# A change to a kernel

A Trainium2 kernel in raw Bass. Each change is traced through the code before it is run; then its result is given, and at the end why.

## The inputs

From the reference program:

~~~python
kernel_name = 'mk_cond_resid_d4_seqx_r4_8ca259'
~~~

The reference program's inputs, by name, type and shape:

~~~text
x: float32 [64, 64, 512]
itok_B_0_3: int32 [64]
itok_B_0_6: int32 [64]
itok_B_0_7: int32 [64]
itok_B_1_198: int32 [64]
L0_cond_W_base: float32 [512, 512]
L0_cond_Wt: float32 [512, 512]
L0_cond_A: float32 [4, 16, 512]
L0_cond_B_w: float32 [4, 512, 16]
L0_cond_Wp: float32 [512, 512]
L0_cond_scaling: float32 [4]
L1_cond_W: float32 [512, 512]
L1_cond_A: float32 [8, 16, 512]
L1_cond_Bm: float32 [8, 512, 16]
L1_cond_scalings: float32 [8]
L2_cond_weights: float32 [8, 64, 64]
L3_cond_weights: float32 [200, 64, 64]
~~~

## The kernel

This version passes the check below. Parts that the changes do not touch are left out, as marked.

~~~python
from contextlib import ExitStack
import concourse.bass as bass
from concourse import mybir
ALU = mybir.AluOpType
ACT = mybir.ActivationFunctionType
F32 = mybir.dt.float32
F32R = mybir.dt.float32r
I32 = mybir.dt.int32
PART = 128
BATCH = 64
SEQ = 64
D = 512
RANK = 16
E0 = 4
E1 = 8
E2 = 8
E3 = 200
KC = D // PART
PAIRS = BATCH * SEQ // PART
QUAD = 4
QUADS = PAIRS // QUAD
R0 = E0 * RANK
R1 = E1 * RANK
EF = E0 * E1
ZR = 4 * RANK
def wait(eng, sem, value):
    if not isinstance(value, int) or value > 0:
        eng.wait_ge(sem, value)
def build(nc, x, e0_ids, e1_ids, e2_ids, e3_ids, w_base, w_t, a0, b0, w_p, s0, w1, a1, b1, s1, w2, w3, out):
    ctx = ExitStack()
    with ctx:
        def sb(name, shape, dt=F32, of=ctx):
            return of.enter_context(nc.sbuf_tensor(name, shape, dt))
        def sem(name):
            return ctx.enter_context(nc.semaphore(name))
        v_table = nc.dram_tensor("v_table", [R0 + R1, 2 * D], F32, kind="Internal").ap()
        ident = sb("ident", [PART, PART])
# ... lines 38 to 48 left out
        first = ExitStack()
# ... lines 50 to 54 left out
        wb_sb = sb("wb_sb", [PART, KC, D], of=second)
        wt_sb = sb("wt_sb", [PART, KC, D], of=second)
        second.close()
        u_sel = [sb(f"u_sel{n}", [PART, KC, 2, ZR // 2]) for n in range(2)]
        v_sel = [sb(f"v_sel{u}", [PART, 2, D], F32R) for u in range(QUAD)]
        third = ExitStack()
        wpT = sb("wpT", [PART, 2, KC, D], F32R, of=third)
        third.close()
        o_sb = sb("o_sb", [PART, QUAD, D])
        yy = [sb(f"yy{u}", [PART, KC, 2, PART], F32R) for u in range(QUAD)]
        wt = sb("wt", [PART, 2, KC, D], F32R)
        wb = sb("wb", [PART, 2, KC, D], F32R)
        g1 = sb("g1", [PART, 2, KC, D], F32R)
# ... lines 68 to 92 left out
        p_now = sb("p_now", [PART, QUAD, SEQ])
        w2_sel = sb("w2_sel", [PART, QUAD, SEQ])
        w3_now = sb("w3_now", [PART, QUAD, SEQ])
        x_raw = sb("x_raw", [PART, QUAD, D])
        z = sb("z", [PART, 2, PART], F32R)
        z_half = sb("z_half", [ZR, 2, SEQ])
        z_sum = sb("z_sum", [ZR, 2, SEQ])
        y_all = [sb(f"y_all{n}", [PART, KC, PART]) for n in range(2)]
        y_ps = ctx.enter_context(nc.psum_tensor("y_ps", [PART, 2, D], F32))
        o_ps = [ctx.enter_context(nc.psum_tensor(f"o_ps{n}", [PART, D], F32)) for n in range(2)]
        z_ps = ctx.enter_context(nc.psum_tensor("z_ps", [PART, D], F32))
        p_ps = ctx.enter_context(nc.psum_tensor("p_ps", [PART, D], F32))
        spare_ps = [ctx.enter_context(nc.psum_tensor(f"spare_ps{n}", [PART, D], F32)) for n in range(2)]
        bank = [y_ps[:, 0, :], p_ps[:, :], y_ps[:, 1, :], spare_ps[0][:, :],
                o_ps[0][:, :], o_ps[1][:, :], z_ps[:, :], spare_ps[1][:, :]]
        ones_set = sem("ones_set")
        ident_set = sem("ident_set")
        ident2_set = sem("ident2_set")
# ... lines 111 to 122 left out
        w3_plus = sem("w3_plus")
        setup_ps = sem("setup_ps")
        setup_act = sem("setup_act")
        setup_dve = sem("setup_dve")
# ... lines 127 to 130 left out
        x_in = [sem(f"x_in{h}") for h in range(2)]
        y_done, yh_set, yl_set = sem("y_done"), sem("yh_set"), sem("yl_set")
        z_halved, z_summed = sem("z_halved"), sem("z_summed")
        yf_set = sem("yf_set")
        u_placed = sem("u_placed")
        z_done, zh_set, zl_set = sem("z_done"), sem("zh_set"), sem("zl_set")
        v_in = [sem(f"v_in{u}") for u in range(QUAD)]
        v_twice = sem("v_twice")
        o_done, o_set = sem("o_done"), sem("o_set")
# ... lines 140 to 143 left out
        ORDER = {"g1_0": 0, "g1_1": 1, "g1_2": 2, "g1_3": 3, "wpT_0": 0, "wpT_1": 1, "wpT_2": 2, "wpT_3": 3,
                 "a1T": 0, "w2T": 1, "a0T": 2, "v0": 3, "v0T": 0, "v1": 1, "gu1T": 2, "cross": 3,
                 "v0g1": 0, "u0T": 1, "gu1": 0, "u0": 3, "up_0": 0, "up_1": 3, "up_2": 2, "up_3": 1,
                 "g01_0": 6, "g01_1": 4, "g01_2": 5, "g01_3": 7}
        ACT_STEPS = ["g1_0", "wb_high_0", "g1_1", "wb_high_1", "g1_2", "g1_3", "b0_high", "wb_high_2", "wb_high_3",
                     "wpT_0", "wpT_1", "wpT_2", "wpT_3", "a1T", "a0T", "wt_high", "v0", "v0T", "v1", "v1_high",
                     "gu1T", "cross_high", "v0g1", "u0T", "gu1", "u0",
                     "g01_0", "g01_1", "g01_2", "g01_3"]
        DVE_STEPS = ["g1_0", "wb_low_0", "g1_1", "wb_low_1", "g1_2", "g1_3", "b0_low", "wb_low_2", "wb_low_3",
# ... lines 153 to 156 left out
        ACT_DONE = {name: n + 1 for n, name in enumerate(ACT_STEPS)}
        DVE_DONE = {name: n + 1 for n, name in enumerate(DVE_STEPS)}
        place = {name: n for n, name in enumerate(ORDER)}
        def y_of(u):
            return y_ps[:, :, D // 2 * (u % 2):D // 2 * (u % 2) + D // 2].rearrange("p b (k t) -> p b k t", k=KC)
        def z_of(rows):
            return z_ps[rows, 0:2 * SEQ].rearrange("p (n t) -> p n t", n=2)
        def next_half(i, h):
            return i + (h + 1) // 2, (h + 1) % 2
        def bank_of(name):
            return bank[ORDER[name]]
        block = ctx.enter_context(nc.Block())
        @block.sync
        def _(sp):
# ... lines 171 to 173 left out
            def load_wb(k):
                sp.dma_start(wb_sb[:, k, :], wb_rows[:, k, :]).then_inc(wb_in[k], 16)
# ... lines 176 to 190 left out
            def load(i, h):
                wait(sp, y_done, QUAD * (i - 1) + 2 * h + 2)
                sp.dma_start(x_raw[:, 2 * h:2 * h + 2, :],
                             x_rows[:, bass.ds(QUAD * i + 2 * h, 2), :]).then_inc(x_in[h], 16)
            def store_last(u):
                sp.wait_ge(o_set, QUAD * (QUADS - 1) + u + 1)
                sp.dma_start(out_rows[:, PAIRS - QUAD + u, :], o_sb[:, u, :]).then_inc(o_out[u // 2], 16)
            def store(i, h):
                sp.wait_ge(o_set, QUAD * i + 2 * h + 2)
                sp.dma_start(out_rows[:, bass.ds(QUAD * i + 2 * h, 2), :],
                             o_sb[:, 2 * h:2 * h + 2, :]).then_inc(o_out[h], 16)
            for h in range(2):
                load(0, h)
            def fetch_v(i, u):
                wait(sp, o_done, QUAD * (i - 1) + u + 1)
                code = sp.value_load(ef_code[0:1, bass.ds(QUAD * i + u, 1)], min_val=0, max_val=(E0 * E1) ** 2 - 1)
                for b in range(2):
                    e = (code >> (5 * b)) & (E0 - 1)
                    f = (code >> (5 * b + 2)) & (E1 - 1)
                    for part, row in ((0, e * RANK), (1, f * RANK + R0)):
                        to = 32 * b + 16 * part
                        sp.dma_start(v_sel[u][to:to + RANK, :, :].rearrange("p h d -> p (h d)").bitcast(F32),
                                     v_table[bass.ds(row, RANK), :]).then_inc(v_in[u], 16)
            sp.wait_ge(setup_dve, DVE_DONE["v1_low"])
            sp.dma_start(v_table[R0:, :],
                         v1_parts[:, :, :].rearrange("p h d -> p (h d)").bitcast(F32)).then_inc(table_out, 16)
            sp.wait_ge(setup_dve, DVE_DONE["v0g1"])
            sp.dma_start(v_table[0:R0, :],
                         v0g1_parts[:, :, :].rearrange("p h d -> p (h d)").bitcast(F32)).then_inc(table_out, 16)
            sp.wait_ge(table_out, 32)
            sp.wait_ge(zero_set, 1 + QUAD)
            sp.wait_ge(code_set, 1)
            for u in range(QUAD):
                fetch_v(0, u)
            def half(i, h, loads=True):
                if loads:
                    load(i + 1 + h, 1 - h)
                for u in range(2 * h, 2 * h + 2):
                    fetch_v(i + 1, u)
                store(i, h)
            load(1, 0)
            for h in range(2):
                half(0, h)
            with sp.Fori(1, QUADS - 2) as i:
                for h in range(2):
                    half(i, h)
            for h in range(2):
                half(QUADS - 2, h, h == 0)
            for u in range(QUAD):
                store_last(u)
            for h in range(2):
                sp.wait_ge(o_out[h], 16 * (QUADS - 1) + 32)
        @block.gpsimd
        def _(pool):
            nc.gpsimd.memset(ident[:, :], 0.0).then_inc(ones_set, 1)
            nc.gpsimd.iota(lane[:, :], pattern=[[0, PAIRS]], base=0, channel_multiplier=1).then_inc(iota_set, 1)
            nc.gpsimd.memset(owner[:, :], 1.0).then_inc(ones_set, 1)
# ... lines 248 to 255 left out
            def gather_w3(pairs):
                for j in pairs:
                    pool.indirect_dma_start(
                        out=w3_all[:, j, :], out_offset=None, in_=w3_flat,
                        in_offset=bass.IndirectOffsetOnAxis(ap=w3_rows[:, j:j + 1], axis=0)
                    ).then_inc(w3_in[min(j // QUAD, 2)], 16)
            def place_u(i, u):
                code = pool.value_load(ef_code[0:1, bass.ds(QUAD * i + u, 1)], min_val=0, max_val=(E0 * E1) ** 2 - 1)
                for b in range(2):
                    for part, e in ((0, (code >> (5 * b)) & (E0 - 1)), (1, ((code >> (5 * b)) & (EF - 1)) + E0)):
                        nc.gpsimd.tensor_copy(
                            u_sel[u % 2][:, :, b, RANK * part:RANK * part + RANK],
                            u_tab[:, :, bass.ds(e, 1), :].rearrange("p k a r -> p k (a r)")
                        ).then_inc(u_placed, 1)
            def plus_wb(k):
                pool.wait_ge(wb_in[k], 16)
                blk = wb_sb[:, k, PART * k:PART * k + PART]
                nc.gpsimd.tensor_tensor(blk, blk, ident[:, :], ALU.add).then_inc(wb_plus, 1)
            for c in range(KC):
                pool.wait_ge(w1_in[c], 16)
                blk = w1_sb[:, c, PART * c:PART * c + PART]
                nc.gpsimd.tensor_tensor(blk, blk, ident[:, :], ALU.add).then_inc(w1_plus, 1)
# ... lines 278 to 287 left out
            gather_w3(range(QUAD, 2 * QUAD))
            pool.wait_ge(wt_split, 1)
            pool.wait_ge(setup_dve, DVE_DONE["wb_low_3"])
            for t in v_sel:
                nc.gpsimd.memset(t[:, 1, :].bitcast(F32), 0.0).then_inc(zero_set, 1)
            pool.wait_ge(code_set, 1)
            pool.wait_ge(setup_act, ACT_DONE["u0"])
            pool.wait_ge(setup_dve, DVE_DONE["up_3"])
            for u in range(2):
                place_u(0, u)
            for i in range(QUADS):
                for h in range(2):
                    to, part = next_half(i, h)
                    if to < QUADS:
                        pool.wait_ge(z_done, 2 * i + h + 1)
                        for u in range(2 * part, 2 * part + 2):
                            place_u(to, u)
                    if h == 0 and i < QUADS - 2:
                        pool.wait_ge(w3_plus, i + 2)
                        gather_w3(range(QUAD * (i + 2), QUAD * (i + 3)))
        @block.scalar
        def _(act):
            def read(name, dst, src):
                act.wait_ge(setup_ps, place[name] + 1)
                nc.scalar.activation(dst, src, ACT.Copy).then_inc(setup_act, 1)
            def high(dst, src):
                nc.scalar.activation(dst, src, ACT.Copy).then_inc(setup_act, 1)
            sc = nc.scalar
            sc.dma_start(s0_sb[:, :], s0.partition_broadcast(PART)).then_inc(b0_in, 16)
# ... lines 317 to 319 left out
            def high_wb(k):
                act.wait_ge(wb_plus, k + 1)
                high(wb[:, 0, k, :], wb_sb[:, k, :])
            def read_g1(k):
                read(f"g1_{k}", g1[:, 0, k, :], bank_of(f"g1_{k}"))
# ... lines 325 to 346 left out
            read("gu1T", gu1T[:, :], bank_of("gu1T"))
            act.wait_ge(setup_dve, DVE_DONE["cross"])
            high(cross[:, 0, :], cross_all[:, :, :, :].rearrange("p f e r -> p (f e r)"))
            read("v0g1", v0g1_parts[:, 0, :], bank_of("v0g1")[0:R0, :])
            read("u0T", u0T[0:R0, :], bank_of("u0T")[0:R0, :])
            read("gu1", gu1[:, :, :, :].rearrange("p k f r -> p (k f r)"), bank_of("gu1"))
            def high_y(i, u):
                act.wait_ge(yf_set, QUAD * i + u + 1)
                wait(act, o_done, QUAD * (i - 1) + u + 1)
                nc.scalar.activation(yy[u][:, :, 0, :], y_all[u % 2][:, :, :], ACT.Copy).then_inc(yh_set, 1)
            def copy_p(i):
                act.wait_ge(p_done, 2 * QUAD * (i + 1))
                wait(act, y_done, QUAD * i)
                nc.scalar.activation(p_now[:, :, :], p_ps[:, 0:QUAD * SEQ].rearrange("p (n d) -> p n d", d=SEQ),
                                     ACT.Copy).then_inc(p_set, 1)
            def double_v(i, u):
                act.wait_ge(v_in[u], 64 * (i + 1))
                wait(act, o_done, QUAD * (i - 1) + u + 1)
                nc.scalar.activation(v_sel[u][ZR:, 0, :], v_sel[u][0:ZR, 0, :].bitcast(F32),
                                     ACT.Copy).then_inc(v_twice, 1)
            def copy_out(i, u):
                act.wait_ge(o_done, QUAD * i + u + 1)
                wait(act, o_out[u // 2], 16 * i)
                nc.scalar.activation(o_sb[:, u, :], o_ps[u % 2][:, :], ACT.Copy).then_inc(o_set, 1)
            def half(i, h, last=False):
                to, part = next_half(i, h)
                more = not (last and h == 1)
                act.wait_ge(z_done, 2 * i + h + 1)
                wait(act, z_summed, 2 * i + h)
                nc.scalar.activation(z_half[:, :, :], z_of(slice(ZR, PART)), ACT.Copy).then_inc(z_halved, 1)
                act.wait_ge(z_summed, 2 * i + h + 1)
                wait(act, o_done, QUAD * i + 2 * h)
                for b in range(2):
                    rows, toks = slice(ZR // 2 * b, ZR // 2 * b + ZR // 2), slice(SEQ * b, SEQ * b + SEQ)
                    nc.scalar.activation(z[rows, :, toks], z_sum[rows, :, :], ACT.Copy).then_inc(zh_set, 1)
                if more:
                    for u in range(2 * part, 2 * part + 2):
                        high_y(to, u)
                if h == 0 and not last:
                    copy_p(i + 1)
                copy_out(i, 2 * h)
                if more:
                    for u in range(2 * part, 2 * part + 2):
                        double_v(to, u)
                copy_out(i, 2 * h + 1)
            read("u0", u_tab[:, :, 0:E0, :].rearrange("p k e r -> p k (e r)"),
                 bank_of("u0")[:, 0:KC * R0].rearrange("p (k r) -> p k r", k=KC))
            act.wait_ge(zero_set, 1)
            copy_p(0)
            for t in range(KC):
                read(f"g01_{t}", g01[:, 0, t, :], bank_of(f"g01_{t}"))
            act.wait_ge(zero_set, 1 + QUAD)
            for u in range(2):
                high_y(0, u)
            for u in range(2):
                double_v(0, u)
            for h in range(2):
                half(0, h)
            with act.Fori(1, QUADS - 1) as i:
                for h in range(2):
                    half(i, h)
            for h in range(2):
                half(QUADS - 1, h, last=True)
        @block.vector
        def _(dve):
            def link(ins):
                steps[0] += 1
                ins.then_inc(code_step, 1)
                dve.wait_ge(code_step, steps[0])
            steps = [0]
            def find_w3_rows():
# ... lines 418 to 428 left out
            def scale(n, b_in, b_sb, b_by, s_sb):
                dve.wait_ge(b_in, 32)
                nc.vector.tensor_tensor(b_by[:, :, :, :].rearrange("p s e r -> p e s r"), b_sb[:, :, :, :],
                                        s_sb[:, :].unsqueeze(2).unsqueeze(3).to_broadcast([PART, n, KC, RANK]),
                                        ALU.mult).then_inc(b_scaled, 1)
            def read(name, dst, src, in1, op):
                dve.wait_ge(setup_ps, place[name] + 1)
                nc.vector.tensor_tensor(dst, src, in1, op).then_inc(setup_dve, 1)
            def low(dst, src, high, ready):
                dve.wait_ge(setup_act, ACT_DONE[ready])
                nc.vector.tensor_tensor(dst, src, high.bitcast(F32), ALU.subtract).then_inc(setup_dve, 1)
            def read_low(name, dst, src, high):
                dve.wait_ge(setup_act, ACT_DONE[name])
                read(name, dst, src, high.bitcast(F32), ALU.subtract)
            def low_wb(k):
                low(wb[:, 1, k, :], wb_sb[:, k, :], wb[:, 0, k, :], f"wb_high_{k}")
            def low_g1(k):
                read_low(f"g1_{k}", g1[:, 1, k, :], bank_of(f"g1_{k}"), g1[:, 0, k, :])
# ... lines 447 to 490 left out
            low(v1_parts[:, 1, :], v1[:, :], v1_parts[:, 0, :], "v1_high")
            dve.wait_ge(ident2_set, 5)
            read("cross", cross_all[:, :, :, :],
                 bank_of("cross")[:, 0:R1].rearrange("p (f r) -> p f r", r=RANK)
                 .unsqueeze(2).to_broadcast([PART, E1, E0, RANK]),
                 owner0[:, :].unsqueeze(1).unsqueeze(3).to_broadcast([PART, E1, E0, RANK]), ALU.mult)
            low(cross[:, 1, :], cross_all[:, :, :, :].rearrange("p f e r -> p (f e r)"), cross[:, 0, :], "cross_high")
            def copy_y(i, u):
                dve.wait_ge(y_done, QUAD * i + u // 2 * 2 + 2)
                wait(dve, z_done, 2 * i + u // 2)
                wait(dve, yh_set, QUAD * i + u - 1)
                nc.vector.tensor_copy(y_all[u % 2][:, :, :].rearrange("p k (b t) -> p b k t", b=2),
                                      y_of(u)).then_inc(yf_set, 1)
            def low_y(i, u):
                dve.wait_ge(yh_set, QUAD * i + u + 1)
                wait(dve, o_done, QUAD * (i - 1) + u + 1)
                nc.vector.tensor_tensor(yy[u][:, :, 1, :], y_all[u % 2][:, :, :],
                                        yy[u][:, :, 0, :].bitcast(F32), ALU.subtract).then_inc(yl_set, 1)
            def sum_z(i, h):
                dve.wait_ge(z_halved, 2 * i + h + 1)
                wait(dve, zh_set, 2 * (2 * i + h))
                nc.vector.tensor_tensor(z_sum[:, :, :], z_of(slice(0, ZR)), z_half[:, :, :],
                                        ALU.add).then_inc(z_summed, 1)
            def low_z(i, h):
                dve.wait_ge(zh_set, 2 * (2 * i + h + 1))
                for b in range(2):
                    rows, toks = slice(ZR // 2 * b, ZR // 2 * b + ZR // 2), slice(SEQ * b, SEQ * b + SEQ)
                    nc.vector.tensor_tensor(z[ZR + ZR // 2 * b:ZR + ZR // 2 * (b + 1), :, toks], z_sum[rows, :, :],
                                            z[rows, :, toks].bitcast(F32), ALU.subtract).then_inc(zl_set, 1)
            def add_w3(i):
                if isinstance(i, int) and i < 2:
                    dve.wait_ge(w3_in[i], 16 * QUAD)
                else:
                    dve.wait_ge(w3_in[2], 16 * QUAD * (i - 1))
                wait(dve, p_done, 2 * QUAD * i)
                nc.vector.tensor_tensor(w3_now[:, :, :], w3_all[:, bass.ds(QUAD * i, QUAD), :], ident2[:, :].unsqueeze(1).to_broadcast([PART, QUAD, SEQ]),
                                        ALU.add).then_inc(w3_plus, 1)
            def load_g(i):
                return dve.value_load(g_code[0:1, bass.ds(i, 1)], min_val=0, max_val=E2 ** (2 * QUAD) - 1)
            def place_w2(i):
                wait(dve, p_done, 2 * QUAD * i)
                code = load_g(i)
                for u in range(QUAD):
                    for b in range(2):
                        g = (code >> (3 * (2 * u + b))) & (E2 - 1)
                        rows = slice(SEQ * b, SEQ * b + SEQ)
                        nc.vector.tensor_copy(w2_sel[rows, u, :],
                                              w2T[rows, bass.ds(g, 1), :].rearrange("p a c -> p (a c)")
                                              ).then_inc(w2_placed, 1)
            def half(i, h, ahead=True, more=True):
                to, part = next_half(i, h)
                sum_z(i, h)
                low_z(i, h)
                if more:
                    for u in range(2 * part, 2 * part + 2):
                        copy_y(to, u)
                    for u in range(2 * part, 2 * part + 2):
                        low_y(to, u)
                if h == 1 and ahead:
                    add_w3(i + 2)
                    place_w2(i + 2)
            add_w3(0)
            dve.wait_ge(setup_dve, DVE_DONE["w2T"])
            dve.wait_ge(code_set, 1)
            place_w2(0)
            read_low("v0g1", v0g1_parts[:, 1, :], bank_of("v0g1")[0:R0, :], v0g1_parts[:, 0, :])
            read_low("u0T", u0T[R0:, :], bank_of("u0T")[0:R0, :], u0T[0:R0, :])
            dve.wait_ge(setup_act, ACT_DONE["gu1"])
            for k in range(KC):
                read(f"up_{k}", u_tab[:, k, E0:, :].rearrange("p (f e) r -> p f e r", f=E1),
                     bank_of(f"up_{k}").rearrange("p (f e r) -> p f e r", f=E1, e=E0),
                     gu1[:, k, :, :].unsqueeze(2).to_broadcast([PART, E1, E0, RANK]), ALU.add)
            for t in range(KC):
                read_low(f"g01_{t}", g01[:, 1, t, :], bank_of(f"g01_{t}"), g01[:, 0, t, :])
            for u in range(2):
                copy_y(0, u)
            for u in range(2):
                low_y(0, u)
            sum_z(0, 0)
            low_z(0, 0)
            add_w3(1)
            place_w2(1)
            for u in range(2, QUAD):
                copy_y(0, u)
            for u in range(2, QUAD):
                low_y(0, u)
            half(0, 1)
            with dve.Fori(1, QUADS - 2) as i:
                for h in range(2):
                    half(i, h)
            for h in range(2):
                half(QUADS - 2, h, ahead=False)
            for h in range(2):
                half(QUADS - 1, h, ahead=False, more=h == 0)
        @block.tensor
        def _(pe):
            def free_bank(name):
                last = None
                for before in list(ORDER)[:place[name]]:
                    if ORDER[before] == ORDER[name]:
                        last = before
                if last in ACT_DONE:
                    pe.wait_ge(setup_act, ACT_DONE[last])
                if last in DVE_DONE:
                    pe.wait_ge(setup_dve, DVE_DONE[last])
            def mm(dst, lhsT, rhs, start, stop):
                return nc.tensor.matmul(dst, lhsT, rhs, start=start, stop=stop)
            def product(dst, lhsT, rhs, chunks=KC):
                for k in range(chunks):
                    for a, b in ((0, 0), (0, 1), (1, 0)):
                        last = mm(dst, lhsT(a, k), rhs(b, k), k == 0 and a == b == 0, k == chunks - 1 and a == 1)
                return last
            def flip(name, src, chunks, rows=PART):
                for k in range(chunks):
                    last = nc.tensor.transpose(bank_of(name)[:, rows * k:rows * k + rows],
                                               src[:, PART * k:PART * k + PART], ident[0:rows, 0:rows])
                last.then_inc(setup_ps, 1)
            def g01_step(k):
                pe.wait_ge(setup_dve, max(DVE_DONE[f"g1_{k}"], DVE_DONE[f"wb_low_{k}"]))
                for t in range(KC):
                    for a, b in ((0, 0), (0, 1), (1, 0)):
                        last = mm(bank_of(f"g01_{t}"), wb[:, a, k, PART * t:PART * t + PART], g1[:, b, k, :],
                                  k == 0 and a == b == 0, k == KC - 1 and a == 1)
                    if k == KC - 1:
                        last.then_inc(setup_ps, 1)
            def keep_warm(count):
                for _ in range(count):
                    nc.tensor.transpose(spare_ps[1][:, 0:PART], ident[:, :], ident[:, :])
            pe.wait_ge(ident_set, 1)
            keep_warm(16)
            for c in range(KC):
# ... lines 622 to 682 left out
            def token_ready(i):
                pe.wait_ge(w2_placed, 2 * QUAD * (i + 1))
                pe.wait_ge(w3_plus, i + 1)
                wait(pe, p_set, i)
            def token_mix(i):
                for u in range(QUAD):
                    for b in range(2):
                        rows = slice(SEQ * b, SEQ * b + SEQ)
                        mm(p_ps[rows, SEQ * u:SEQ * u + SEQ], w2_sel[rows, u, :], w3_now[rows, u, :],
                           True, True).then_inc(p_done, 1)
            def mix_ready(i, h):
                pe.wait_ge(x_in[h], 16 * (i + 1))
                pe.wait_ge(p_set, i + 1)
            def mix(h):
                for u in range(2 * h, 2 * h + 2):
                    for k in range(KC):
                        for half in range(2):
                            to = slice(SEQ * half, SEQ * half + SEQ)
                            col = D // 2 * (u % 2) + SEQ * k
                            d = PART * k + SEQ * half
                            for b in range(2):
                                rows = slice(SEQ * b, SEQ * b + SEQ)
                                last = mm(y_ps[to, b, col:col + SEQ], x_raw[rows, u, d:d + SEQ], p_now[rows, u, :],
                                          True, True)
                    last.then_inc(y_done, 1)
            def apply(i, u):
                n = u % 2
                wait(pe, o_set, QUAD * i + u - 1)
                pe.wait_ge(yl_set, QUAD * i + u + 1)
                for k in range(KC):
                    mm(o_ps[n][:, :], yy[u][:, k, 0, :], g01[:, 0, k, :], k == 0, False)
                    mm(o_ps[n][:, :], yy[u][:, k, 0, :], g01[:, 1, k, :], False, False)
                    mm(o_ps[n][:, :], yy[u][:, k, 1, :], g01[:, 0, k, :], False, False)
                pe.wait_ge(zl_set, 2 * (2 * i + u // 2 + 1))
                pe.wait_ge(v_twice, QUAD * i + u + 1)
                mm(o_ps[n][:, :], z[:, n, :], v_sel[u][:, 0, :], False, False)
                mm(o_ps[n][:, :], z[:, n, :], v_sel[u][:, 1, :], False, True).then_inc(o_done, 1)
            def half(i, h, first=False, last=False):
                to, part = next_half(i, h)
                more = not (last and h == 1)
                pe.wait_ge(yf_set, QUAD * i + 2 * h + 2)
                pe.wait_ge(u_placed, 4 * (QUAD * i + 2 * h + 2))
                if more:
                    mix_ready(to, part)
                if h == 0 and not first and not last:
                    token_ready(i + 1)
                wait(pe, z_summed, 2 * i + h)
                for n in range(2):
                    for k in range(KC // 2):
                        for s in range(2):
                            for b in range(2):
                                row = ZR * s + ZR // 2 * b
                                done = mm(z_ps[row:row + ZR // 2, SEQ * n:SEQ * n + SEQ], u_sel[n][:, 2 * k + s, b, :],
                                          y_all[n][:, 2 * k + s, SEQ * b:SEQ * b + SEQ], k == 0, k == KC // 2 - 1)
                done.then_inc(z_done, 1)
                if more:
                    mix(part)
                if h == 0 and not first and not last:
                    token_mix(i + 1)
                apply(i, 2 * h)
                if h == 0 and first:
                    token_ready(1)
                    token_mix(1)
                apply(i, 2 * h + 1)
            free_bank("gu1")
            pe.wait_ge(setup_act, ACT_DONE["gu1T"])
            flip("gu1", gu1T, KC)
            free_bank("u0")
            pe.wait_ge(setup_dve, DVE_DONE["u0T"])
            pe.wait_ge(ident2_set, 5)
            for k in range(KC):
# ... lines 754 to 756 left out
            for k in range(KC):
                free_bank(f"up_{k}")
                for b in range(2):
                    last = mm(bank_of(f"up_{k}"), u0T[:, PART * k:PART * k + PART], cross[:, b, :], b == 0, b == 1)
                last.then_inc(setup_ps, 1)
            g01_step(2)
            pe.wait_ge(setup_dve, DVE_DONE["up_3"])
            token_ready(0)
            token_mix(0)
            g01_step(3)
            mix_ready(0, 0)
            mix(0)
            pe.wait_ge(setup_dve, DVE_DONE["g01_3"])
            for h in range(2):
                half(0, h, first=True)
            with pe.Fori(1, QUADS - 1) as i:
                for h in range(2):
                    half(i, h)
            for h in range(2):
                half(QUADS - 1, h, last=True)
_INS = ['x', 'itok_B_0_3', 'itok_B_0_6', 'itok_B_0_7', 'itok_B_1_198',
        'L0_cond_W_base', 'L0_cond_Wt', 'L0_cond_A', 'L0_cond_B_w', 'L0_cond_Wp', 'L0_cond_scaling',
        'L1_cond_W', 'L1_cond_A', 'L1_cond_Bm', 'L1_cond_scalings', 'L2_cond_weights', 'L3_cond_weights']
def kernel(**inputs):
# ... lines 781 to 786 left out
    for name in _INS:
        a = _np.ascontiguousarray(inputs[name])
        arrays[f"in_{name}_dram"] = a
        args.append(nc.dram_tensor(f"in_{name}_dram", a.shape, _mybir.dt.from_np(a.dtype), kind="ExternalInput").ap())
    args.append(nc.dram_tensor("out_dram", (BATCH, SEQ, D), F32, kind="ExternalOutput").ap())
# ... lines 792 to 795 left out
~~~

## The check

Each version is built for the chip and then run in the instruction-level simulator with its race detector on. The run must end, and the outputs must be finite and agree with the reference within bounds. A version can fail by a data race, a semaphore race, a deadlock, NaN or inf, wrong values, a read of memory that it has not written, or a refusal by the build. The simulator fills memory that was never written with NaN and refuses most reads of bytes that still belong to an earlier tile.

## Change 1, to the kernel above

~~~diff
--- before.py
+++ after.py
@@ -55,7 +55,7 @@
         wb_sb = sb("wb_sb", [PART, KC, D], of=second)
         wt_sb = sb("wt_sb", [PART, KC, D], of=second)
         second.close()
-        u_sel = [sb(f"u_sel{n}", [PART, KC, 2, ZR // 2]) for n in range(2)]
+        u_sel = [sb(f"u_sel{u}", [PART, KC, 2, ZR // 2]) for u in range(QUAD)]
         v_sel = [sb(f"v_sel{u}", [PART, 2, D], F32R) for u in range(QUAD)]
         third = ExitStack()
         wpT = sb("wpT", [PART, 2, KC, D], F32R, of=third)
@@ -94,17 +94,16 @@
         w2_sel = sb("w2_sel", [PART, QUAD, SEQ])
         w3_now = sb("w3_now", [PART, QUAD, SEQ])
         x_raw = sb("x_raw", [PART, QUAD, D])
-        z = sb("z", [PART, 2, PART], F32R)
-        z_half = sb("z_half", [ZR, 2, SEQ])
-        z_sum = sb("z_sum", [ZR, 2, SEQ])
-        y_all = [sb(f"y_all{n}", [PART, KC, PART]) for n in range(2)]
-        y_ps = ctx.enter_context(nc.psum_tensor("y_ps", [PART, 2, D], F32))
+        z = sb("z", [PART, QUAD, PART], F32R)
+        z_half = sb("z_half", [ZR, QUAD, SEQ])
+        z_sum = sb("z_sum", [ZR, QUAD, SEQ])
+        y_all = [sb(f"y_all{u}", [PART, KC, PART]) for u in range(QUAD)]
+        y_ps = ctx.enter_context(nc.psum_tensor("y_ps", [PART, QUAD, D], F32))
         o_ps = [ctx.enter_context(nc.psum_tensor(f"o_ps{n}", [PART, D], F32)) for n in range(2)]
         z_ps = ctx.enter_context(nc.psum_tensor("z_ps", [PART, D], F32))
         p_ps = ctx.enter_context(nc.psum_tensor("p_ps", [PART, D], F32))
-        spare_ps = [ctx.enter_context(nc.psum_tensor(f"spare_ps{n}", [PART, D], F32)) for n in range(2)]
-        bank = [y_ps[:, 0, :], p_ps[:, :], y_ps[:, 1, :], spare_ps[0][:, :],
-                o_ps[0][:, :], o_ps[1][:, :], z_ps[:, :], spare_ps[1][:, :]]
+        bank = [y_ps[:, 0, :], p_ps[:, :], y_ps[:, 1, :], y_ps[:, 2, :],
+                o_ps[0][:, :], o_ps[1][:, :], z_ps[:, :], y_ps[:, 3, :]]
         ones_set = sem("ones_set")
         ident_set = sem("ident_set")
         ident2_set = sem("ident2_set")
@@ -144,7 +143,7 @@
         ORDER = {"g1_0": 0, "g1_1": 1, "g1_2": 2, "g1_3": 3, "wpT_0": 0, "wpT_1": 1, "wpT_2": 2, "wpT_3": 3,
                  "a1T": 0, "w2T": 1, "a0T": 2, "v0": 3, "v0T": 0, "v1": 1, "gu1T": 2, "cross": 3,
                  "v0g1": 0, "u0T": 1, "gu1": 0, "u0": 3, "up_0": 0, "up_1": 3, "up_2": 2, "up_3": 1,
-                 "g01_0": 6, "g01_1": 4, "g01_2": 5, "g01_3": 7}
+                 "g01_0": 6, "g01_1": 4, "g01_2": 5, "g01_3": 1}
         ACT_STEPS = ["g1_0", "wb_high_0", "g1_1", "wb_high_1", "g1_2", "g1_3", "b0_high", "wb_high_2", "wb_high_3",
                      "wpT_0", "wpT_1", "wpT_2", "wpT_3", "a1T", "a0T", "wt_high", "v0", "v0T", "v1", "v1_high",
                      "gu1T", "cross_high", "v0g1", "u0T", "gu1", "u0",
@@ -158,11 +157,9 @@
         DVE_DONE = {name: n + 1 for n, name in enumerate(DVE_STEPS)}
         place = {name: n for n, name in enumerate(ORDER)}
         def y_of(u):
-            return y_ps[:, :, D // 2 * (u % 2):D // 2 * (u % 2) + D // 2].rearrange("p b (k t) -> p b k t", k=KC)
+            return y_ps[:, u // 2 * 2:u // 2 * 2 + 2, D // 2 * (u % 2):D // 2 * (u % 2) + D // 2].rearrange("p b (k t) -> p b k t", k=KC)
         def z_of(rows):
-            return z_ps[rows, 0:2 * SEQ].rearrange("p (n t) -> p n t", n=2)
-        def next_half(i, h):
-            return i + (h + 1) // 2, (h + 1) % 2
+            return z_ps[rows, 0:QUAD * SEQ].rearrange("p (n t) -> p n t", n=QUAD)
         def bank_of(name):
             return bank[ORDER[name]]
         block = ctx.enter_context(nc.Block())
@@ -222,20 +219,20 @@
             sp.wait_ge(code_set, 1)
             for u in range(QUAD):
                 fetch_v(0, u)
-            def half(i, h, loads=True):
+            def turn(i, loads=True):
                 if loads:
-                    load(i + 1 + h, 1 - h)
-                for u in range(2 * h, 2 * h + 2):
-                    fetch_v(i + 1, u)
-                store(i, h)
-            load(1, 0)
+                    for h in range(2):
+                        load(i + 2, h)
+                for h in range(2):
+                    for u in range(2 * h, 2 * h + 2):
+                        fetch_v(i + 1, u)
+                    store(i, h)
             for h in range(2):
-                half(0, h)
+                load(1, h)
+            turn(0)
             with sp.Fori(1, QUADS - 2) as i:
-                for h in range(2):
-                    half(i, h)
-            for h in range(2):
-                half(QUADS - 2, h, h == 0)
+                turn(i)
+            turn(QUADS - 2, loads=False)
             for u in range(QUAD):
                 store_last(u)
             for h in range(2):
@@ -264,7 +261,7 @@
                 for b in range(2):
                     for part, e in ((0, (code >> (5 * b)) & (E0 - 1)), (1, ((code >> (5 * b)) & (EF - 1)) + E0)):
                         nc.gpsimd.tensor_copy(
-                            u_sel[u % 2][:, :, b, RANK * part:RANK * part + RANK],
+                            u_sel[u][:, :, b, RANK * part:RANK * part + RANK],
                             u_tab[:, :, bass.ds(e, 1), :].rearrange("p k a r -> p k (a r)")
                         ).then_inc(u_placed, 1)
             def plus_wb(k):
@@ -293,18 +290,16 @@
             pool.wait_ge(code_set, 1)
             pool.wait_ge(setup_act, ACT_DONE["u0"])
             pool.wait_ge(setup_dve, DVE_DONE["up_3"])
-            for u in range(2):
+            for u in range(QUAD):
                 place_u(0, u)
-            for i in range(QUADS):
-                for h in range(2):
-                    to, part = next_half(i, h)
-                    if to < QUADS:
-                        pool.wait_ge(z_done, 2 * i + h + 1)
-                        for u in range(2 * part, 2 * part + 2):
-                            place_u(to, u)
-                    if h == 0 and i < QUADS - 2:
-                        pool.wait_ge(w3_plus, i + 2)
-                        gather_w3(range(QUAD * (i + 2), QUAD * (i + 3)))
+            gather_w3(range(2 * QUAD, 3 * QUAD))
+            for i in range(QUADS - 1):
+                if i < QUADS - 3:
+                    pool.wait_ge(w3_plus, i + 3)
+                    gather_w3(range(QUAD * (i + 3), QUAD * (i + 4)))
+                pool.wait_ge(z_done, i + 1)
+                for u in range(QUAD):
+                    place_u(i + 1, u)
         @block.scalar
         def _(act):
             def read(name, dst, src):
@@ -353,7 +348,7 @@
             def high_y(i, u):
                 act.wait_ge(yf_set, QUAD * i + u + 1)
                 wait(act, o_done, QUAD * (i - 1) + u + 1)
-                nc.scalar.activation(yy[u][:, :, 0, :], y_all[u % 2][:, :, :], ACT.Copy).then_inc(yh_set, 1)
+                nc.scalar.activation(yy[u][:, :, 0, :], y_all[u][:, :, :], ACT.Copy).then_inc(yh_set, 1)
             def copy_p(i):
                 act.wait_ge(p_done, 2 * QUAD * (i + 1))
                 wait(act, y_done, QUAD * i)
@@ -368,27 +363,31 @@
                 act.wait_ge(o_done, QUAD * i + u + 1)
                 wait(act, o_out[u // 2], 16 * i)
                 nc.scalar.activation(o_sb[:, u, :], o_ps[u % 2][:, :], ACT.Copy).then_inc(o_set, 1)
-            def half(i, h, last=False):
-                to, part = next_half(i, h)
-                more = not (last and h == 1)
-                act.wait_ge(z_done, 2 * i + h + 1)
-                wait(act, z_summed, 2 * i + h)
+            def turn(i, first=False, ahead=True, more=True):
+                act.wait_ge(z_done, i + 1)
+                wait(act, z_summed, i)
                 nc.scalar.activation(z_half[:, :, :], z_of(slice(ZR, PART)), ACT.Copy).then_inc(z_halved, 1)
-                act.wait_ge(z_summed, 2 * i + h + 1)
-                wait(act, o_done, QUAD * i + 2 * h)
+                act.wait_ge(z_summed, i + 1)
+                wait(act, o_done, QUAD * i)
                 for b in range(2):
                     rows, toks = slice(ZR // 2 * b, ZR // 2 * b + ZR // 2), slice(SEQ * b, SEQ * b + SEQ)
                     nc.scalar.activation(z[rows, :, toks], z_sum[rows, :, :], ACT.Copy).then_inc(zh_set, 1)
-                if more:
-                    for u in range(2 * part, 2 * part + 2):
-                        high_y(to, u)
-                if h == 0 and not last:
-                    copy_p(i + 1)
-                copy_out(i, 2 * h)
-                if more:
-                    for u in range(2 * part, 2 * part + 2):
-                        double_v(to, u)
-                copy_out(i, 2 * h + 1)
+                if ahead and not first:
+                    copy_p(i + 2)
+                for u in range(2):
+                    double_v(i, u)
+                for u in range(QUAD):
+                    copy_out(i, u)
+                    if first and u == 1:
+                        copy_p(1)
+                    if u < 2:
+                        double_v(i, u + 2)
+                    if more and not first:
+                        high_y(i + 1, u)
+                if first:
+                    for u in range(QUAD):
+                        high_y(1, u)
+                    copy_p(2)
             read("u0", u_tab[:, :, 0:E0, :].rearrange("p k e r -> p k (e r)"),
                  bank_of("u0")[:, 0:KC * R0].rearrange("p (k r) -> p k r", k=KC))
             act.wait_ge(zero_set, 1)
@@ -396,17 +395,13 @@
             for t in range(KC):
                 read(f"g01_{t}", g01[:, 0, t, :], bank_of(f"g01_{t}"))
             act.wait_ge(zero_set, 1 + QUAD)
-            for u in range(2):
+            for u in range(QUAD):
                 high_y(0, u)
-            for u in range(2):
-                double_v(0, u)
-            for h in range(2):
-                half(0, h)
-            with act.Fori(1, QUADS - 1) as i:
-                for h in range(2):
-                    half(i, h)
-            for h in range(2):
-                half(QUADS - 1, h, last=True)
+            turn(0, first=True)
+            with act.Fori(1, QUADS - 2) as i:
+                turn(i)
+            turn(QUADS - 2, ahead=False)
+            turn(QUADS - 1, ahead=False, more=False)
         @block.vector
         def _(dve):
             def link(ins):
@@ -497,22 +492,22 @@
             low(cross[:, 1, :], cross_all[:, :, :, :].rearrange("p f e r -> p (f e r)"), cross[:, 0, :], "cross_high")
             def copy_y(i, u):
                 dve.wait_ge(y_done, QUAD * i + u // 2 * 2 + 2)
-                wait(dve, z_done, 2 * i + u // 2)
-                wait(dve, yh_set, QUAD * i + u - 1)
-                nc.vector.tensor_copy(y_all[u % 2][:, :, :].rearrange("p k (b t) -> p b k t", b=2),
+                wait(dve, z_done, i)
+                wait(dve, yh_set, QUAD * (i - 1) + u + 1)
+                nc.vector.tensor_copy(y_all[u][:, :, :].rearrange("p k (b t) -> p b k t", b=2),
                                       y_of(u)).then_inc(yf_set, 1)
             def low_y(i, u):
                 dve.wait_ge(yh_set, QUAD * i + u + 1)
                 wait(dve, o_done, QUAD * (i - 1) + u + 1)
-                nc.vector.tensor_tensor(yy[u][:, :, 1, :], y_all[u % 2][:, :, :],
+                nc.vector.tensor_tensor(yy[u][:, :, 1, :], y_all[u][:, :, :],
                                         yy[u][:, :, 0, :].bitcast(F32), ALU.subtract).then_inc(yl_set, 1)
-            def sum_z(i, h):
-                dve.wait_ge(z_halved, 2 * i + h + 1)
-                wait(dve, zh_set, 2 * (2 * i + h))
+            def sum_z(i):
+                dve.wait_ge(z_halved, i + 1)
+                wait(dve, zh_set, 2 * i)
                 nc.vector.tensor_tensor(z_sum[:, :, :], z_of(slice(0, ZR)), z_half[:, :, :],
                                         ALU.add).then_inc(z_summed, 1)
-            def low_z(i, h):
-                dve.wait_ge(zh_set, 2 * (2 * i + h + 1))
+            def low_z(i):
+                dve.wait_ge(zh_set, 2 * (i + 1))
                 for b in range(2):
                     rows, toks = slice(ZR // 2 * b, ZR // 2 * b + ZR // 2), slice(SEQ * b, SEQ * b + SEQ)
                     nc.vector.tensor_tensor(z[ZR + ZR // 2 * b:ZR + ZR // 2 * (b + 1), :, toks], z_sum[rows, :, :],
@@ -537,18 +532,19 @@
                         nc.vector.tensor_copy(w2_sel[rows, u, :],
                                               w2T[rows, bass.ds(g, 1), :].rearrange("p a c -> p (a c)")
                                               ).then_inc(w2_placed, 1)
-            def half(i, h, ahead=True, more=True):
-                to, part = next_half(i, h)
-                sum_z(i, h)
-                low_z(i, h)
+            def turn(i, ahead=True, more=True):
+                sum_z(i)
+                low_z(i)
                 if more:
-                    for u in range(2 * part, 2 * part + 2):
-                        copy_y(to, u)
-                    for u in range(2 * part, 2 * part + 2):
-                        low_y(to, u)
-                if h == 1 and ahead:
-                    add_w3(i + 2)
-                    place_w2(i + 2)
+                    for u in range(QUAD):
+                        copy_y(i + 1, u)
+                    low_y(i + 1, 0)
+                if ahead:
+                    place_w2(i + 3)
+                    add_w3(i + 3)
+                if more:
+                    for u in range(1, QUAD):
+                        low_y(i + 1, u)
             add_w3(0)
             dve.wait_ge(setup_dve, DVE_DONE["w2T"])
             dve.wait_ge(code_set, 1)
@@ -562,26 +558,28 @@
                      gu1[:, k, :, :].unsqueeze(2).to_broadcast([PART, E1, E0, RANK]), ALU.add)
             for t in range(KC):
                 read_low(f"g01_{t}", g01[:, 1, t, :], bank_of(f"g01_{t}"), g01[:, 0, t, :])
-            for u in range(2):
+            for u in range(QUAD):
                 copy_y(0, u)
             for u in range(2):
                 low_y(0, u)
-            sum_z(0, 0)
-            low_z(0, 0)
-            add_w3(1)
-            place_w2(1)
-            for u in range(2, QUAD):
-                copy_y(0, u)
+            sum_z(0)
+            low_z(0)
             for u in range(2, QUAD):
                 low_y(0, u)
-            half(0, 1)
-            with dve.Fori(1, QUADS - 2) as i:
-                for h in range(2):
-                    half(i, h)
-            for h in range(2):
-                half(QUADS - 2, h, ahead=False)
-            for h in range(2):
-                half(QUADS - 1, h, ahead=False, more=h == 0)
+            for i in range(1, 3):
+                add_w3(i)
+                place_w2(i)
+            for u in range(QUAD):
+                copy_y(1, u)
+            for u in range(QUAD):
+                low_y(1, u)
+            add_w3(3)
+            place_w2(3)
+            with dve.Fori(1, QUADS - 3) as i:
+                turn(i)
+            turn(QUADS - 3, ahead=False)
+            turn(QUADS - 2, ahead=False)
+            turn(QUADS - 1, ahead=False, more=False)
         @block.tensor
         def _(pe):
             def free_bank(name):
@@ -605,17 +603,19 @@
                     last = nc.tensor.transpose(bank_of(name)[:, rows * k:rows * k + rows],
                                                src[:, PART * k:PART * k + PART], ident[0:rows, 0:rows])
                 last.then_inc(setup_ps, 1)
+            def g01_part(k, t):
+                for a, b in ((0, 0), (0, 1), (1, 0)):
+                    last = mm(bank_of(f"g01_{t}"), wb[:, a, k, PART * t:PART * t + PART], g1[:, b, k, :],
+                              k == 0 and a == b == 0, k == KC - 1 and a == 1)
+                if k == KC - 1:
+                    last.then_inc(setup_ps, 1)
             def g01_step(k):
                 pe.wait_ge(setup_dve, max(DVE_DONE[f"g1_{k}"], DVE_DONE[f"wb_low_{k}"]))
-                for t in range(KC):
-                    for a, b in ((0, 0), (0, 1), (1, 0)):
-                        last = mm(bank_of(f"g01_{t}"), wb[:, a, k, PART * t:PART * t + PART], g1[:, b, k, :],
-                                  k == 0 and a == b == 0, k == KC - 1 and a == 1)
-                    if k == KC - 1:
-                        last.then_inc(setup_ps, 1)
+                for t in range(KC - 1):
+                    g01_part(k, t)
             def keep_warm(count):
                 for _ in range(count):
-                    nc.tensor.transpose(spare_ps[1][:, 0:PART], ident[:, :], ident[:, :])
+                    nc.tensor.transpose(y_ps[:, 3, 0:PART], ident[:, :], ident[:, :])
             pe.wait_ge(ident_set, 1)
             keep_warm(16)
             for c in range(KC):
@@ -690,11 +690,12 @@
                         rows = slice(SEQ * b, SEQ * b + SEQ)
                         mm(p_ps[rows, SEQ * u:SEQ * u + SEQ], w2_sel[rows, u, :], w3_now[rows, u, :],
                            True, True).then_inc(p_done, 1)
-            def mix_ready(i, h):
-                pe.wait_ge(x_in[h], 16 * (i + 1))
+            def mix_ready(i):
+                for h in range(2):
+                    pe.wait_ge(x_in[h], 16 * (i + 1))
                 pe.wait_ge(p_set, i + 1)
-            def mix(h):
-                for u in range(2 * h, 2 * h + 2):
+            def mix():
+                for u in range(QUAD):
                     for k in range(KC):
                         for half in range(2):
                             to = slice(SEQ * half, SEQ * half + SEQ)
@@ -702,48 +703,47 @@
                             d = PART * k + SEQ * half
                             for b in range(2):
                                 rows = slice(SEQ * b, SEQ * b + SEQ)
-                                last = mm(y_ps[to, b, col:col + SEQ], x_raw[rows, u, d:d + SEQ], p_now[rows, u, :],
+                                last = mm(y_ps[to, u // 2 * 2 + b, col:col + SEQ], x_raw[rows, u, d:d + SEQ], p_now[rows, u, :],
                                           True, True)
                     last.then_inc(y_done, 1)
-            def apply(i, u):
+            def apply(i, u, first=False):
                 n = u % 2
                 wait(pe, o_set, QUAD * i + u - 1)
                 pe.wait_ge(yl_set, QUAD * i + u + 1)
                 for k in range(KC):
+                    if first:
+                        pe.wait_ge(setup_dve, DVE_DONE[f"g01_{k}"])
                     mm(o_ps[n][:, :], yy[u][:, k, 0, :], g01[:, 0, k, :], k == 0, False)
                     mm(o_ps[n][:, :], yy[u][:, k, 0, :], g01[:, 1, k, :], False, False)
                     mm(o_ps[n][:, :], yy[u][:, k, 1, :], g01[:, 0, k, :], False, False)
-                pe.wait_ge(zl_set, 2 * (2 * i + u // 2 + 1))
+                pe.wait_ge(zl_set, 2 * (i + 1))
                 pe.wait_ge(v_twice, QUAD * i + u + 1)
-                mm(o_ps[n][:, :], z[:, n, :], v_sel[u][:, 0, :], False, False)
-                mm(o_ps[n][:, :], z[:, n, :], v_sel[u][:, 1, :], False, True).then_inc(o_done, 1)
-            def half(i, h, first=False, last=False):
-                to, part = next_half(i, h)
-                more = not (last and h == 1)
-                pe.wait_ge(yf_set, QUAD * i + 2 * h + 2)
-                pe.wait_ge(u_placed, 4 * (QUAD * i + 2 * h + 2))
-                if more:
-                    mix_ready(to, part)
-                if h == 0 and not first and not last:
-                    token_ready(i + 1)
-                wait(pe, z_summed, 2 * i + h)
-                for n in range(2):
+                mm(o_ps[n][:, :], z[:, u, :], v_sel[u][:, 0, :], False, False)
+                mm(o_ps[n][:, :], z[:, u, :], v_sel[u][:, 1, :], False, True).then_inc(o_done, 1)
+            def reduce(i):
+                pe.wait_ge(yf_set, QUAD * (i + 1))
+                pe.wait_ge(u_placed, 4 * QUAD * (i + 1))
+                wait(pe, z_summed, i)
+                for u in range(QUAD):
                     for k in range(KC // 2):
                         for s in range(2):
                             for b in range(2):
                                 row = ZR * s + ZR // 2 * b
-                                done = mm(z_ps[row:row + ZR // 2, SEQ * n:SEQ * n + SEQ], u_sel[n][:, 2 * k + s, b, :],
-                                          y_all[n][:, 2 * k + s, SEQ * b:SEQ * b + SEQ], k == 0, k == KC // 2 - 1)
+                                done = mm(z_ps[row:row + ZR // 2, SEQ * u:SEQ * u + SEQ], u_sel[u][:, 2 * k + s, b, :],
+                                          y_all[u][:, 2 * k + s, SEQ * b:SEQ * b + SEQ], k == 0, k == KC // 2 - 1)
                 done.then_inc(z_done, 1)
+            def turn(i, ahead=True, more=True):
                 if more:
-                    mix(part)
-                if h == 0 and not first and not last:
-                    token_mix(i + 1)
-                apply(i, 2 * h)
-                if h == 0 and first:
-                    token_ready(1)
-                    token_mix(1)
-                apply(i, 2 * h + 1)
+                    mix_ready(i + 1)
+                if ahead:
+                    token_ready(i + 2)
+                reduce(i)
+                if more:
+                    mix()
+                if ahead:
+                    token_mix(i + 2)
+                for u in range(QUAD):
+                    apply(i, u)
             free_bank("gu1")
             pe.wait_ge(setup_act, ACT_DONE["gu1T"])
             flip("gu1", gu1T, KC)
@@ -764,16 +764,25 @@
             token_ready(0)
             token_mix(0)
             g01_step(3)
-            mix_ready(0, 0)
-            mix(0)
-            pe.wait_ge(setup_dve, DVE_DONE["g01_3"])
-            for h in range(2):
-                half(0, h, first=True)
-            with pe.Fori(1, QUADS - 1) as i:
-                for h in range(2):
-                    half(i, h)
-            for h in range(2):
-                half(QUADS - 1, h, last=True)
+            mix_ready(0)
+            mix()
+            for k in range(KC):
+                g01_part(k, KC - 1)
+            reduce(0)
+            for u in range(2):
+                apply(0, u, u == 0)
+            token_ready(1)
+            token_mix(1)
+            apply(0, 2)
+            mix_ready(1)
+            mix()
+            token_ready(2)
+            token_mix(2)
+            apply(0, QUAD - 1)
+            with pe.Fori(1, QUADS - 2) as i:
+                turn(i)
+            turn(QUADS - 2, ahead=False)
+            turn(QUADS - 1, ahead=False, more=False)
 _INS = ['x', 'itok_B_0_3', 'itok_B_0_6', 'itok_B_0_7', 'itok_B_1_198',
         'L0_cond_W_base', 'L0_cond_Wt', 'L0_cond_A', 'L0_cond_B_w', 'L0_cond_Wp', 'L0_cond_scaling',
         'L1_cond_W', 'L1_cond_A', 'L1_cond_Bm', 'L1_cond_scalings', 'L2_cond_weights', 'L3_cond_weights']
~~~

### Trace

1. The hunks in order:
- u_sel, z, z_half, z_sum and y_all grow from 2 to QUAD = 4 parts. y_ps takes 4 banks and spare_ps goes; bank 3 becomes y_ps[:,2] and bank 7 becomes y_ps[:,3].
- g01_3 moves from bank 7 to bank 1 (p_ps). y_of and z_of are re-indexed.
- SP: `turn` loads i+2, fetches i+1, stores i.
- Pool: place_u by whole turns, with w3 gathers one turn earlier.
- ACT: `turn`, with copy_p(i+2) and double_v(i,·) inside turn i.
- DVE: copy_y, sum_z and low_z by turn; add_w3/place_w2 at i+3.
- PE: g01_part, keep_warm on y_ps[:,3], mix over four u, reduce, and a rewritten prologue.

2. Space. PSUM: 4+2+1+1 = 8 banks, exactly full. SBUF grows by u_sel 2048, z 1024, z_half 512, z_sum 512 and y_all 4096 = 8192 bytes per partition. The total cannot be formed, since declarations are left out. The visible large tensors leave room below the roughly 208 KiB that the Trainium skill's SBUF page gives as usable.

3. Overlays. After `second.close()` the bytes of wb_sb and wt_sb (16 KiB) are reused. If placed as a stack, u_sel takes 0–4K, v_sel 4–20K and wpT 20–36K. Does an enlarged tensor hit a live one? place_u waits for `DVE_DONE["up_3"]`, past wb_low_3. The v_sel memsets wait for `wt_split` and wb_low_3, and lie below wpT. The o_sb and yy writes follow z_done and yf_set, long after wpT's use. No new overlap appears.

4. Setup banks. mix(0) writes y banks 0..3, that is banks 0, 2, 3 and 7. Their last users are up_0, up_2, up_1 and keep_warm. PE waits for up_3, DVE's last up step; keep_warm is PE's own. Bank 1: token_mix(0) follows up_3; g01_part(k,3) follows `mix_ready(0)`, hence p_set>=1, so copy_p(0) has read it. The `setup_ps` increments still come in ORDER order, with g01_3 last.

5. The removed line `pe.wait_ge(setup_dve, DVE_DONE["g01_3"])` protected z_ps (g01_0), o_ps[0] (g01_1) and o_ps[1] (g01_2). Does reduce(0) overwrite g01_0 too early? It waits for yf_set>=4. The copy_y(0,·) instructions follow every read_low g01_t on DVE, whose queue the PSUM page calls strict FIFO, with the next op starting after the pipe empties (vector page). Each read_low waited for ACT's read, so both readers are finished. apply(0,0) comes later and also waits for each g01_k before reading it; after k=3, g01_3 has left p_ps, so token_mix(1) may overwrite it.

6. Could that order make a cycle? PE issues g01_part(3,3) before reduce(0). ACT does copy_p(0), g01_0..3, then high_y(0,0..3). DVE does read_low g01, copy_y(0,0..3), low_y 0 and 1, sum_z. No party waits on a later step.

7. Prologue on PE: apply(0,0), apply(0,1), token_mix(1), apply(0,2), mix for 1, token_mix(2), apply(0,3). token_ready(1) needs w2_placed 16 and w3_plus 2, from DVE after low_y(0,3), whose yh_set values are already supplied. ACT gives double_v(0,2) before copy_p(1), so v_twice>=3 arrives. mix_ready(1) needs p_set 2 from copy_p(1), after copy_out(0,1), with p_done 16. token_ready(2) needs w3_plus 3 and w2_placed 24, with p_done 16 available. apply(0,3) needs v_twice 4, from double_v(0,3) after copy_p(1). No cycle.

8. Middle trip i=1. PE: mix_ready(2) needs p_set 3 (copy_p(2) at the end of ACT's first turn); token_ready(3) needs w2_placed 32 and w3_plus 4 (DVE prologue). reduce(1) needs yf_set 8, u_placed 32 and z_summed 1. Pool at i=0 waits for w3_plus 3, then z_done 1, and then place_u(1) makes 32. mix gives y_done 12, token_mix(3) gives p_done 32. ACT's copy_p(3) waits for exactly those. DVE copies y(2), then low_y(2,0) needs high_y(2,0), which follows copy_out(1,0); place_w2(4) needs p_done 32; add_w3(4) needs w3_in[2] 192.

9. Gathers share w3_in[2]. Could another gather fill the count? Gather i+3 starts after w3_plus i+3, so after add_w3(i+2) consumed gather i+2. Gather 2 is alone at first, being the first on that semaphore; gather 1 uses w3_in[1]. Counts 64, 128, 192 ... 384 match `16 * QUAD * (i - 1)` for i=2..7. Pool's last is i=4, gather 7.

10. Overwrites inside a turn. copy_y(i,u) waits for z_done i (reduce read y_all) and yh_set 4(i-1)+u+1 (high_y read it). mix for i+1 follows reduce(i)'s yf_set 4(i+1), so y_ps was copied. While DVE copies u=0,1 from banks 0,1 after y_done 4i+2, PE writes u=2,3 to banks 2,3. Row half b goes to its own bank. z is rewritten after o_done 4i; z_ps after z_summed i; p_now after y_done 4(i+2) in copy_p(i+2); p_ps after p_set i+2.

11. z_ps matmuls: `k == 0` starts in each 32-row quadrant for each u. The clear covers the whole bank by quadrant, but the group for u ends before u+1 begins, so its sums stay. Columns 0..255 fit a bank.

12. SP. turn(0) loads 2 after y_done 6 and 8; mix for 1 does not depend on fetch_v(1) or store(0). turn(i) loads i+2 after mix for i+1, whose x was loaded in turn i-1. x_in[h] never has two loads outstanding, as y_done implies the former was consumed. fetch_v(i+1,u) waits for o_done 4i+u+1, which also follows double_v's read. ACT's copy_out(i) waits for store(i-1), already issuable.

13. Last trips. DVE's Fori 1..4 adds w3 4..7; PE and ACT Fori 1..5 make token_mix and copy_p 3..7. turn(6) mixes 7; turn(7) only reduces and applies. p_set ends at 8 and o_set at 32.

14. z's off-diagonal blocks need zeros for all four u. The memset is left out, so nothing is claimed about its slice; the printed lines wait for zero_set.

15. No fault follows from the printed lines. The riskiest new access is reduce(0) writing z_ps over g01_0, closed by `pe.wait_ge(yf_set, QUAD * (i + 1))` behind DVE's FIFO. The unseen SBUF total and z's zeroing remain small risks. The forecast is a pass.

Verdict before the run: it passes the check (chance of passing: 82 in 100).

### Result

The version passed the check.

## Why change 1 passed

A near version failed with a data race:

~~~text
PsumBankConflict: PSUM bank conflict (core 0): PE WRITE(y_ps) and the earlier Activation READ(y_ps) both use PSUM bank 3, partitions 0-31, and nothing orders them: the earlier instruction is Activation instruction #36 and engine PE is only synchronized with Activation instructions through #32.
Prior Instruction I-2921 : ACT Activation wait:S[setup_ps]>=28 out=[dt.float32r@g01_set+1536:[[4096, 128], [1, 512]]] in=[dt.float32@y_ps_set+1536:[[2048, 128], [1, 512]], 0, 1, 0] func=ActivationFunctionType.Copy  update:S[setup_act]++1
[cut]
~~~

From that version to this one:

~~~diff
--- before.py
+++ after.py
@@ -144,5 +144,5 @@
                  "a1T": 0, "w2T": 1, "a0T": 2, "v0": 3, "v0T": 0, "v1": 1, "gu1T": 2, "cross": 3,
                  "v0g1": 0, "u0T": 1, "gu1": 0, "u0": 3, "up_0": 0, "up_1": 3, "up_2": 2, "up_3": 1,
-                 "g01_0": 6, "g01_1": 4, "g01_2": 5, "g01_3": 7}
+                 "g01_0": 6, "g01_1": 4, "g01_2": 5, "g01_3": 1}
         ACT_STEPS = ["g1_0", "wb_high_0", "g1_1", "wb_high_1", "g1_2", "g1_3", "b0_high", "wb_high_2", "wb_high_3",
                      "wpT_0", "wpT_1", "wpT_2", "wpT_3", "a1T", "a0T", "wt_high", "v0", "v0T", "v1", "v1_high",
@@ -604,12 +604,14 @@
                                                src[:, PART * k:PART * k + PART], ident[0:rows, 0:rows])
                 last.then_inc(setup_ps, 1)
+            def g01_part(k, t):
+                for a, b in ((0, 0), (0, 1), (1, 0)):
+                    last = mm(bank_of(f"g01_{t}"), wb[:, a, k, PART * t:PART * t + PART], g1[:, b, k, :],
+                              k == 0 and a == b == 0, k == KC - 1 and a == 1)
+                if k == KC - 1:
+                    last.then_inc(setup_ps, 1)
             def g01_step(k):
                 pe.wait_ge(setup_dve, max(DVE_DONE[f"g1_{k}"], DVE_DONE[f"wb_low_{k}"]))
-                for t in range(KC):
-                    for a, b in ((0, 0), (0, 1), (1, 0)):
-                        last = mm(bank_of(f"g01_{t}"), wb[:, a, k, PART * t:PART * t + PART], g1[:, b, k, :],
-                                  k == 0 and a == b == 0, k == KC - 1 and a == 1)
-                    if k == KC - 1:
-                        last.then_inc(setup_ps, 1)
+                for t in range(KC - 1):
+                    g01_part(k, t)
             def keep_warm(count):
                 for _ in range(count):
@@ -705,9 +707,11 @@
                                           True, True)
                     last.then_inc(y_done, 1)
-            def apply(i, u):
+            def apply(i, u, first=False):
                 n = u % 2
                 wait(pe, o_set, QUAD * i + u - 1)
                 pe.wait_ge(yl_set, QUAD * i + u + 1)
                 for k in range(KC):
+                    if first:
+                        pe.wait_ge(setup_dve, DVE_DONE[f"g01_{k}"])
                     mm(o_ps[n][:, :], yy[u][:, k, 0, :], g01[:, 0, k, :], k == 0, False)
                     mm(o_ps[n][:, :], yy[u][:, k, 0, :], g01[:, 1, k, :], False, False)
@@ -763,8 +767,9 @@
             mix_ready(0)
             mix()
-            pe.wait_ge(setup_dve, DVE_DONE["g01_3"])
+            for k in range(KC):
+                g01_part(k, KC - 1)
             reduce(0)
             for u in range(2):
-                apply(0, u)
+                apply(0, u, u == 0)
             token_ready(1)
             token_mix(1)
~~~

The place most easily broken is `mix()` for turn 0, which now writes all four banks of `y_ps`. In the near version `"g01_3": 7` put the last g01 product in `y_ps[:, 3, :]`, and `pe.wait_ge(setup_dve, DVE_DONE["g01_3"])` stood after `mix()`. The message shows it: ACT #36 waits `setup_ps` >= 28, one more than the place of g01_3, and reads at `y_ps_set+1536`, which is bank 3. PE was synchronized only through #32, which is likely `copy_p(0)`, just ahead of the four g01 reads. So `mix()` could write the bank while ACT still read it, and could overwrite the product.

This version sets `"g01_3": 1`, the `p_ps` bank, and issues `g01_part(k, KC - 1)` after `mix()`. `mix_ready(0)` has waited for `p_set` >= 1, so `copy_p(0)` has read `p_ps`. `token_mix(1)` refills the bank only after `apply(0, u, u == 0)` has waited for each `DVE_DONE[f"g01_{k}"]`.

`reduce(0)` reuses g01_0's bank behind `yf_set` >= 4, whose copies follow every `read_low` of g01 on DVE.

The rule is the PSUM page's and the message's: two engines may not use one bank and quadrant unordered.

On a chip. No chip run of this version is shown, and a pass in the simulator leaves that open.

The trace in hindsight. The forecast was right. Steps 4 and 5 decided it: step 4 shows `mix(0)` meeting only old setup users in the four banks and g01_3 entering `p_ps` after `copy_p(0)`; step 5 shows it leaving before `token_mix(1)`. Step 5's "with the next op starting after the pipe empties" drops the Vector page's limit: an op that is not held starts earlier. The PSUM page's strict FIFO and the completion of the later copies carry the point. The other counts hold on recount: 8192 bytes, w3 counts 64 to 384, `p_set` 8, `o_set` 32. Steps 2, 3 and 14 rested partly on left-out lines; the pass settles SBUF space and the zeros of `z` for the build and simulator. Step 15 ranked `reduce(0)` first, while the near version broke at g01_3's bank.

To carry over. When a buffer grows into PSUM banks that setup results used, check for each result still unread whether the first loop write to that bank comes before the wait on its reader.
